# A change to a kernel

A Trainium2 kernel in raw Bass. Each change is traced through the code before it is run; then its result is given, and at the end why.

## The inputs

From the reference program:

~~~python
kernel_name = 'mk_lm_tower_d1_tok_ids768_r4_bd8a55'
~~~

The reference program's inputs, by name, type and shape:

~~~text
x: int32 [16, 128]
itok_BS_0_15: int32 [16, 128]
itok_BS_0_3: int32 [16, 128]
itok_BS_0_9999: int32 [16, 128]
itok_BS_0_2047: int32 [16, 128]
fside_BS_age_tau: float32 [16, 128]
fside_BS_delays_tau: float32 [16, 128]
L0_tok_word_table: float32 [8000, 192]
L0_tok_modalities_table: float32 [16, 192]
L0_tok_seg_table: float32 [4, 192]
L0_tok_npi_table: float32 [2500, 192]
L0_tok_posi_table: float32 [512, 192]
L0_tok_age_w: float32 [1, 191]
L0_tok_age_b: float32 [191]
L0_tok_age_w0: float32 [1, 1]
L0_tok_age_b0: float32 [1]
L0_tok_delay_w: float32 [1, 191]
L0_tok_delay_b: float32 [191]
L0_tok_delay_w0: float32 [1, 1]
L0_tok_delay_b0: float32 [1]
L0_tok_ln_gamma: float32 [192]
L0_tok_ln_beta: float32 [192]
L0_attn_qkv_w: float32 [576, 192]
L0_attn_qkv_b: float32 [576]
L0_attn_proj_w: float32 [192, 192]
L0_attn_proj_b: float32 [192]
L0_attn_q_norm_w: float32 [16]
L0_attn_k_norm_w: float32 [16]
L0_ffn_ln_w: float32 [192]
L0_ffn_w_router: float32 [192, 16]
L0_ffn_wi: float32 [16, 192, 768]
L0_ffn_wo: float32 [16, 768, 192]
~~~

## The kernel

This version passes the check below. Parts that the changes do not touch are left out, as marked.

~~~python
from contextlib import ExitStack
import concourse.bass as bass
from concourse import mybir
F32 = mybir.dt.float32
BF16 = mybir.dt.bfloat16
I32 = mybir.dt.int32
U32 = mybir.dt.uint32
ALU = mybir.AluOpType
ACT = mybir.ActivationFunctionType
AX = mybir.AxisListType.X
P = 128
NSEQ = 16
D = 192
HALF = D // 2
HEADS = 12
HD = D // HEADS
GROUPS = 3
CHUNKS = HEADS // GROUPS
HPAD = 32
NE = 16
CAP = 64
FF = 768
FC = FF // P
SLOTS = NSEQ * CAP
BT = P // 2
SPLIT = SLOTS // BT
NLISTS = NE * SPLIT
D2 = D - P
WI2 = FF // 2
WI_COLS = FF + WI2
WO_COLS = FC * D
WCOL = WI_COLS + WO_COLS
REST = (slice(D2, P), slice(0, D2))
REST_D = (slice(P, D), slice(0, D2))
GW = GROUPS * HPAD
MODAL_V, SEG_V, WORD_V, NPI_V, POS_V = 16, 4, 8000, 2500, 512
T2V = D - 1
NPAIR = NSEQ // 2
NBLK = NSEQ * P // BT + NE
NTILE = NBLK // 2
ROW = 2 * D + 1
BIG = float(1 << 20)
RSQRT_BITS = 1597463007.0
ROUND = 12582912.0
TWO_PI = 6.283185307179586
TWO_PI_HI = 6.28125
TWO_PI_LO = TWO_PI - TWO_PI_HI
# ... lines 48 to 56 stand in the diff
    with ctx:
        def sb(name, shape, dt=F32):
            return ctx.enter_context(nc.sbuf_tensor(name, shape, dt))
        sems = {}
        def sem(name):
            if name not in sems:
                sems[name] = ctx.enter_context(nc.semaphore("s_" + name))
            return sems[name]
        weights = sb("weights", [P, NE * WCOL])
        w_by_expert = weights[:, :].rearrange("p (e c) -> p e c", e=NE)
        shared = sb("shared", [P, SHARED])
        def carver(ap, start, end):
            at = [start]
            def carve(cols):
                a = at[0]
                at[0] += cols
# ... lines 73 to 90 stand in the diff
        pvT = [share_a(HEADS * HPAD) for _ in range(2)]
        nT = oT
# ... lines 93 to 100 stand in the diff
        o_sb = [share_a(D) for _ in range(2)]
        hid = share_b(FF)
        hidT = share_b(FC * P)
        res = [share_b(D) for _ in range(2)]
        gT = share_b(2 * P)
        grow = [share_b(ROW) for _ in range(4)]
        ident = sb("ident", [P, P])
        identb = sb("identb", [P, 3, P], BF16)
        guard16 = [sb(f"guard16{u}", [P, GW], BF16) for u in range(2)]
        guardT = [sb(f"guardT{u}", [GW, P], BF16) for u in range(2)]
        wrout = sb("wrout", [HALF, 2, NE])
        vectors = sb("vectors", [P, 7, D])
        t2v_w, t2v_b = vectors[:, 0:2, :], vectors[:, 2:4, :]
        gamma_bc, beta_bc, lnw_bc = (vectors[:, k, :] for k in (4, 5, 6))
        tau = sb("tau", [P, 2, NSEQ])
        ids = sb("ids", [P, NSEQ, 4], I32)
        pair_table = shared[0:MODAL_V * SEG_V, 0:2 * D]
        rawid = shared[:, 2 * D:2 * D + 5 * NSEQ].bitcast(I32).rearrange("p (k n) -> p k n", k=5)
        wrapped = shared[:, 2 * D + 5 * NSEQ:2 * D + 10 * NSEQ].rearrange("p (k n) -> p k n", k=5)
        qk_norm = sb("qk_norm", [GW, 2])
        qk_scale = sb("qk_scale", [GW, 1])
        mhalf = sb("mhalf", [P, 2])
        expert_iota = sb("expert_iota", [P, NE])
        token_iota = sb("token_iota", [P, NSEQ])
        pair_small = sb("small", [P, 2, 160])
        small = [pair_small[:, u, :] for u in range(2)]
        ms_qk = sb("ms_qk", [P, 2, 2 * HEADS])
        rs_qk = sb("rs_qk", [P, 2, 2 * HEADS])
        nr_qk = sb("nr_qk", [P, 2, 2 * HEADS])
        idx4 = [sb(f"idx4{u}", [P, 4], I32) for u in range(2)]
        slots = sb("slot_i", [P, 2], I32)
        slot_i = [slots[:, u:u + 1] for u in range(2)]
        tops = sb("top_i", [P, 2, 8], U32)
        top_i = [tops[:, u, :] for u in range(2)]
        onehot16 = [sb(f"onehot16{u}", [P, NE], BF16) for u in range(2)]
        total = sb("total", [P, NE])
        no_token = shared[:, 1152:1152 + P].bitcast(I32)
        tok_col = [sb(f"tok_col{u}", [P, 1], I32) for u in range(2)]
        list_edge = sb("list_edge", [P, SPLIT])
        plan = shared[:, 5888:6288]
        blk_idx = sb("blk_idx", [P, NTILE])
        blk_pen = sb("blk_pen", [P, NTILE])
        blk_col = sb("blk_col", [P, NTILE], I32)
        blk_entry = sb("blk_entry", [P, NTILE], I32)
        blk_token = sb("blk_token", [P, NTILE], I32)
        half_pos = sb("half_pos", [P, 1])
        low_half = sb("low_half", [P, 1])
        oidx = [sb(f"oidx{u}", [P, 1], I32) for u in range(2)]
        psum = [ctx.enter_context(nc.psum_tensor(f"psum{u}", [P, 4, 512], F32)) for u in range(2)]
        psum_s = [psum[u][:, 0:3, :] for u in range(2)]
        psum_m = [psum[u][:, 3, :] for u in range(2)]
        def cols(tile, start, n):
            return tile[:, start:start + n]
        def both(start):
            return pair_small[:, :, start]
        STATS, MV, RSTD1, MV2, RSTD2, MV3, RSTD3, SSQ, RSTDN = 0, 8, 10, 12, 14, 16, 18, 20, 22
        NMR1, NMR2, NMR3, STATS3, RSUM, TOP, NEGTOP, EXPS, ZSUM, ONEH, SCR = 24, 25, 26, 28, 72, 84, 92, 93, 109, 110, 126
        TOPF, PRIO, BASE, KEEP, DEST, SPLITNO = 144, 145, 146, 147, 148, 149
        pair_dram = nc.dram_tensor("pair_rows", [MODAL_V * SEG_V, D], F32).ap()
        rows = nc.dram_tensor("token_rows", [NSEQ * P, ROW], F32).ap()
        lists = nc.dram_tensor("expert_lists", [BT * NLISTS, 1], I32).ap()
        def freed(eng, semaphore, value):
            if not isinstance(value, int) or value > 0:
                eng.wait_ge(semaphore, value)
        def seqs(i):
            return [(u, 2 * i + u) for u in range(2)]
        def further(i):
            return not isinstance(i, int) or i + 3 < NPAIR
        def phase_a(start, eng, back, route):
            start()
            back(0, True, True, False)
            with eng.Fori(1, NPAIR - 3) as i:
                back(i, True, True, True)
            back(NPAIR - 3, True, True, True)
# ... lines 175 to 182 stand in the diff
        @block.sync
        def _(sp):
            def load(name, dst, src):
                sp.dma_start(dst, src).then_inc(sem(name), 16)
            load("raw_ids", rawid[:, :, :], t["ids"].rearrange("k p n -> p k n"))
            load("pair_parts", pair_table[:, 0:D], t["modal_table"].unsqueeze(1).broadcast_to([MODAL_V, SEG_V, D]))
            load("pair_parts", pair_table[:, D:2 * D], t["seg_table"].unsqueeze(0).broadcast_to([MODAL_V, SEG_V, D]))
            load("vectors", tau[:, :, :], t["taus"].rearrange("k p n -> p k n"))
            load("vectors", vectors[:, :, :], t["vectors"].partition_broadcast(P))
            sp.wait_ge(sem("pair_sum"), 1)
            load("pair_stored", pair_dram, pair_table[:, 0:D])
            load("const", wqkv[0:HALF, 0, :], t["qkv_wT"][0:HALF, :])
            load("const", wqkv[0:HALF + 1, 1, :], t["qkv_wT"][HALF:D + 1, :])
            load("const", wproj[0:HALF, 0, :], t["proj_wT"][0:HALF, :])
            load("const", wproj[0:HALF + 1, 1, :], t["proj_wT"][HALF:D + 1, :])
            load("const", wrout[:, :, :], t["w_router"].rearrange("(k p) f -> p k f", p=HALF))
# ... lines 199 to 244 stand in the diff
            sp.wait_ge(sem("scattered0"), 16 * (NTILE // 2))
            sp.wait_ge(sem("scattered1"), 16 * (NTILE // 2))
        @block.gpsimd
        def _(pool):
            turn = {name: pool.alloc_register("turn_" + name) for name in ("idx4", "rp", "dest")}
            for name, first in (("idx4", 9), ("rp", 1), ("dest", 1)):
                pool.reg_mov(turn[name], first)
            def arrived(name, value):
                if isinstance(value, int):
                    pool.wait_ge(sem(name), value)
                else:
                    pool.wait_ge(sem(name), turn[name])
                    pool.reg_add(turn[name], turn[name], 1)
            nc.gpsimd.memset(ident[:, :], 0.0).then_inc(sem("g"), 1)
            nc.gpsimd.memset(identb[:, :, :], 1.0).then_inc(sem("g"), 1)
            pool.wait_ge(sem("g"), 2)
            nc.gpsimd.affine_select(out=ident[:, :], in_=ident[:, :], compare_op=ALU.not_equal, fill=1.0,
                                    base=0, pattern=[[-1, P]], channel_multiplier=1).then_inc(sem("ident"), 1)
            nc.gpsimd.affine_select(out=identb[:, 2, :], in_=identb[:, 2, :], compare_op=ALU.is_equal, fill=0.0,
                                    base=0, pattern=[[-1, P]], channel_multiplier=1).then_inc(sem("ident"), 1)
            nc.gpsimd.affine_select(out=identb[:, 0, :], in_=identb[:, 0, :], compare_op=ALU.is_ge, fill=0.0,
                                    base=0, pattern=[[1, P]], channel_multiplier=-1).then_inc(sem("ident"), 1)
            nc.gpsimd.memset(mhalf[:, :], -0.5).then_inc(sem("g"), 1)
            nc.gpsimd.iota(expert_iota[:, :], [[1, NE]], base=0, channel_multiplier=0,
                           allow_small_or_imprecise_dtypes=True).then_inc(sem("ident"), 1)
            nc.gpsimd.iota(token_iota[:, :], [[P, NSEQ]], base=0, channel_multiplier=1,
                           allow_small_or_imprecise_dtypes=True).then_inc(sem("ident"), 1)
            nc.gpsimd.iota(list_edge[:, :], [[BT, SPLIT]], base=BT, channel_multiplier=0,
                           allow_small_or_imprecise_dtypes=True).then_inc(sem("ident"), 1)
            nc.gpsimd.iota(blk_idx[:, :], [[2, NTILE]], base=0, channel_multiplier=0,
                           allow_small_or_imprecise_dtypes=True).then_inc(sem("ident"), 1)
            G = nc.gpsimd
            def gather_tables(i, u):
                n = 2 * i + u
                freed(pool, sem("summed"), 2 * i)
                G.tensor_copy(idx4[u][:, :], ids[:, bass.ds(n, 1), :].rearrange("p a k -> p (a k)")).then_inc(sem("idx4"), 1)
                arrived("idx4", n + 1)
                for k, table in enumerate((t["word_table"], t["npi_table"], t["posi_table"], pair_dram)):
                    if k == 3 and isinstance(i, int) and n == 0:
                        pool.wait_ge(sem("pair_stored"), 16)
                    G.indirect_dma_start(
                        out=terms[u][:, k * D:(k + 1) * D], out_offset=None, in_=table,
                        in_offset=bass.IndirectOffsetOnAxis(ap=idx4[u][:, k:k + 1], axis=0),
                    ).then_inc(sem(f"gathered{u}"), 16)
            def power(i, src, made, done):
                pool.wait_ge(sem(made), i + 1)
                G.tensor_tensor(both(src[1]), both(src[0]), mhalf[:, :], ALU.pow).then_inc(sem(done), 1)
            def embed(i):
                power(i, (MV + 1, RSTD1), "var1", "rstd1")
            def scale_shift(i):
                for u, n in seqs(i):
                    h = h_all[:, bass.ds(n * D, D)]
                    pool.wait_ge(sem("ident"), 7)
                    pool.wait_ge(sem("ln1a"), n + 1)
                    G.tensor_tensor(h, h, gamma_bc, ALU.mult).then_inc(sem("ln1b"), 1)
                for u, n in seqs(i):
                    h = h_all[:, bass.ds(n * D, D)]
                    pool.wait_ge(sem("ident"), 7)
                    pool.wait_ge(sem("ln1b"), n + 1)
                    G.tensor_tensor(h, h, beta_bc, ALU.add).then_inc(sem("h"), 1)
            def unrouted(i, u):
                n = 2 * i + u
                arrived("rp", n + 1)
                G.tensor_scalar(x2[u], row[u][:, 0:D], row[u][:, 2 * D:2 * D + 1], None, ALU.mult).then_inc(sem("rp_n"), 1)
                pool.wait_ge(sem("rp_n"), n + 1)
                G.tensor_tensor(x2[u], x2[u], row[u][:, D:2 * D], ALU.add).then_inc(sem("out0"), 1)
            def enlist(i, u):
                if u == 0:
                    arrived("dest", i + 1)
                G.indirect_dma_start(
                    out=lists, out_offset=bass.IndirectOffsetOnAxis(ap=slot_i[u], axis=0),
                    in_=tok_col[u][:, :], in_offset=None, bounds_check=BT * NLISTS - 1, oob_is_err=False,
                ).then_inc(sem("listed"), 16)
            def start():
                for i in range(2):
                    for u in range(2):
                        gather_tables(i, u)
                    embed(i)
                    if i == 0:
                        pool.wait_ge(sem("vectors"), 32)
# ... lines 325 to 334 left out
            def back(i, with_front, with_tok, with_route):
# ... lines 336 to 351 left out
                for u, n in seqs(i):
                    pool.wait_ge(sem("x2"), n + 1)
                    G.tensor_tensor(row[u][:, D:2 * D], x2[u], h1[u], ALU.add).then_inc(sem("base"), 1)
# ... lines 355 to 358 left out
            pool.wait_ge(sem("listed"), 16 * NSEQ)
            def list_tile(q):
                pool.wait_ge(sem("blk_entry"), 1)
                G.indirect_dma_start(
                    out=blk_token[:, q:q + 1], out_offset=None, in_=lists,
                    in_offset=bass.IndirectOffsetOnAxis(ap=blk_entry[:, q:q + 1], axis=0),
                ).then_inc(sem(f"blk_token{q % 4}"), 16)
            def gather_rows(q):
                pool.wait_ge(sem(f"blk_token{q % 4}"), 16 * (q // 4 + 1))
                G.indirect_dma_start(
                    out=grow[q % 4], out_offset=None, in_=rows,
                    in_offset=bass.IndirectOffsetOnAxis(ap=blk_token[:, q:q + 1], axis=0),
                ).then_inc(sem(f"rows{q % 4}"), 16)
            def scatter(q):
                pool.wait_ge(sem("res"), q + 1)
                G.indirect_dma_start(
                    out=out, out_offset=bass.IndirectOffsetOnAxis(ap=oidx[q % 2][:, :], axis=0),
                    in_=res[q % 2], in_offset=None, bounds_check=NSEQ * P - 1, oob_is_err=False,
# ... lines 377 to 379 left out
            pool.wait_ge(sem("out_plain"), 32 * (NSEQ - 2))
# ... lines 381 to 394 left out
        def _(act):
# ... lines 396 to 398 left out
            def sines(i):
                for u, n in seqs(i):
                    r = turns[u].rearrange("p (k d) -> p k d", k=2)
                    a = terms[u][:, 4 * D:6 * D].rearrange("p (k d) -> p k d", k=2)
                    act.wait_ge(sem("reduced"), n + 1)
                    S.activation(a[:, :, 0:T2V], r[:, :, 0:T2V], ACT.Sin).then_inc(sem("sin"), 1)
            def ln1(i):
                for u, n in seqs(i):
                    h = h_all[:, bass.ds(n * D, D)]
                    act.wait_ge(sem("nmr1"), i + 1)
                    normalize(h, h, u, RSTD1, NMR1).then_inc(sem("ln1a"), 1)
            def attn_in(i):
                for u, n in seqs(i):
                    act.wait_ge(sem("nmr2"), i + 1)
                    freed(act, sem("p_xT"), 2 * i)
                    normalize(xn[u], h_all[:, bass.ds(n * D, D)], u, RSTD2, NMR2).then_inc(sem("xn"), 1)
# ... lines 415 to 422 left out
            def values(i, u):
# ... lines 424 to 426 left out
                S.copy(v_aug[u].rearrange("p (h d) -> p h d", d=HPAD)[:, :, 0:HD],
                       psum_s[u][:, 1, 0:D].rearrange("p (h d) -> p h d", d=HD)).then_inc(sem("v"), 1)
            def copy_pv(i, u):
                act.wait_ge(sem("p_pv"), 2 * i + u + 1)
                S.copy(pvT[u], psum_m[u][:, 0:HEADS * HPAD]).then_inc(sem("pvT"), 1)
# ... lines 432 to 443 left out
            def exp_logits(i):
                for u, n in seqs(i):
                    act.wait_ge(sem("negtop"), i + 1)
                    act.wait_ge(sem("topi"), n + 1)
                    S.activation(cols(small[u], EXPS, NE), psum_m[u][:, LG:LG + NE], ACT.Exp,
# ... lines 449 to 473 left out
            def back(i, with_front, with_tok, with_route):
# ... lines 475 to 505 left out
                for u, n in seqs(i):
                    act.wait_ge(sem("nmr3"), i + 1)
                    freed(act, sem("out_plain"), 64 * i)
                    normalize(x2[u], h1[u], u, RSTD3, NMR3).then_inc(sem("x2"), 1)
                for u, n in seqs(i):
                    act.wait_ge(sem("x2"), n + 1)
                    S.activation(o_sb[u], x2[u], ACT.Square, accum_out=cols(small[u], SSQ + 1, 1)).then_inc(sem("ssq"), 1)
# ... lines 513 to 515 left out
            hid_ps = psum[0][:, 0:2, 0:WI2]
            hidT_ps = psum[1][:, 0:2, :].rearrange("p b c -> p (b c)")[:, 0:FC * P]
# ... lines 518 to 526 left out
            for u, n in seqs(NPAIR - 1):
# ... lines 528 to 530 left out
                act.dma_start(rows[n * P:(n + 1) * P, :], row[u]).then_inc(sem("rows_last"), 16)
            for u, n in seqs(NPAIR - 1):
                act.wait_ge(sem("out0"), n + 1)
                act.dma_start(out[n * P:(n + 1) * P, :], x2[u]).then_inc(sem("out_last"), 16)
# ... lines 535 to 545 left out
        def _(dve):
# ... lines 547 to 549 left out
            for u in range(2):
                for tile in (xT[u], oT[u]):
                    V.memset(tile[HALF:HALF + 1, :], 1.0).then_inc(sem("ones"), 1)
                V.memset(v_aug[u].rearrange("p (h d) -> p h d", d=HPAD)[:, :, HD:HD + 1], 1.0).then_inc(sem("ones"), 1)
                V.memset(v_aug[u].rearrange("p (h d) -> p h d", d=HPAD)[:, :, HD + 1:HPAD], 0.0).then_inc(sem("ones"), 1)
# ... lines 555 to 557 left out
            tables = list(enumerate((WORD_V, NPI_V, POS_V, MODAL_V, SEG_V)))
            for k, rows in tables:
                V.tensor_scalar(wrapped[:, k, :], rawid[:, k, :], 0.0, float(rows), ALU.is_lt, ALU.mult).then_inc(sem("wrap"), 1)
            for k, rows in tables:
                dve.wait_ge(sem("wrap"), k + 1)
                V.tensor_tensor(wrapped[:, k, :], wrapped[:, k, :], rawid[:, k, :], ALU.add).then_inc(sem("wrap"), 1)
            for k, rows in tables:
                dve.wait_ge(sem("wrap"), len(tables) + k + 1)
                V.tensor_scalar(wrapped[:, k, :], wrapped[:, k, :], 0.0, float(rows - 1), ALU.max, ALU.min).then_inc(sem("wrap"), 1)
# ... lines 567 to 581 left out
            def reduce_args(i):
                a = [terms[u][:, 4 * D:6 * D].rearrange("p (k d) -> p k d", k=2) for u in range(2)]
                for u, n in seqs(i):
                    freed(dve, sem("summed"), 2 * i)
                    for k in range(2):
                        V.scalar_tensor_tensor(a[u][:, k, :], t2v_w[:, k, :], tau[:, k, bass.ds(n, 1)], t2v_b[:, k, :],
                                               ALU.mult, ALU.add).then_inc(sem("arg"), 1)
                r = [turns[u].rearrange("p (k d) -> p k d", k=2) for u in range(2)]
# ... lines 590 to 596 left out
            def reduce_args_on(i):
                a = [terms[u][:, 4 * D:6 * D].rearrange("p (k d) -> p k d", k=2) for u in range(2)]
                r = [turns[u].rearrange("p (k d) -> p k d", k=2) for u in range(2)]
# ... lines 600 to 627 left out
            def h_of(u, n):
                return h_all[:, bass.ds(n * D, D)]
            def sum_terms(i):
                for u, n in seqs(i):
                    dve.wait_ge(sem("sin"), n + 1)
                    dve.wait_ge(sem(f"gathered{u}"), 64 * (i + 1))
                    V.tensor_tensor(terms[u][:, 0:3 * D], terms[u][:, 0:3 * D], terms[u][:, 3 * D:6 * D], ALU.add).then_inc(sem("added0"), 1)
                for u, n in seqs(i):
                    dve.wait_ge(sem("added0"), n + 1)
                    V.tensor_tensor(terms[u][:, 0:D], terms[u][:, 0:D], terms[u][:, D:2 * D], ALU.add).then_inc(sem("added1"), 1)
                for u, n in seqs(i):
                    dve.wait_ge(sem("added1"), n + 1)
                    V.tensor_tensor(h_of(u, n), terms[u][:, 0:D], terms[u][:, 2 * D:3 * D], ALU.add).then_inc(sem("summed"), 1)
                variance(i, h_of, "summed", "var1", STATS, MV, LN_EPS, "1")
# ... lines 642 to 644 left out
            def head_norm(i):
# ... lines 646 to 661 left out
                for u, n in seqs(i):
                    V.tensor_tensor(qk_pad[u].rearrange("p (h d) -> p h d", d=HPAD)[:, :, 0:HD],
                                    psum_s[u][:, 0, 0:2 * D].rearrange("p (h d) -> p h d", d=HD),
                                    rs_qk[:, u, :].unsqueeze(2).broadcast_to([P, 2 * HEADS, HD]), ALU.mult).then_inc(sem("qk"), 1)
            def guard(i, u):
                dve.wait_ge(sem("p_guard"), 2 * i + u + 1)
                V.tensor_reduce(guard16[u][:, :].rearrange("p (g c) -> p g c", c=HPAD)[:, :, 0:CHUNKS],
                                psum_s[u].rearrange("p g (c m) -> p g c m", m=P), AX,
                                ALU.max).then_inc(sem("guard"), 1)
            def attended(i, u):
                n = 2 * i + u
                pv = psum_m[u][:, 0:HEADS * HPAD].rearrange("p (h d) -> p h d", d=HPAD)
                dve.wait_ge(sem("p_pvback"), n + 1)
                freed(dve, sem("ssq"), 2 * i)
                V.reciprocal(cols(small[u], RSUM, HEADS), pv[:, :, HD]).then_inc(sem("rsum"), 1)
                dve.wait_ge(sem("rsum"), n + 1)
                V.tensor_tensor(o_sb[u].rearrange("p (h d) -> p h d", d=HD), pv[:, :, 0:HD],
                                cols(small[u], RSUM, HEADS).unsqueeze(2).broadcast_to([P, HEADS, HD]),
# ... lines 680 to 686 left out
            def experts_in(i):
                dve.wait_ge(sem("ssq"), 2 * i + 2)
                V.tensor_scalar(both(SSQ), both(SSQ + 1), 1.0 / D, RMS_EPS, ALU.mult, ALU.add).then_inc(sem("ssq_e"), 1)
                for u, n in seqs(i):
                    dve.wait_ge(sem("rstdn"), i + 1)
                    freed(dve, sem("out_plain"), 64 * i)
                    V.scalar_tensor_tensor(row[u][:, 0:D], x2[u], cols(small[u], RSTDN, 1), lnw_bc,
                                           ALU.mult, ALU.mult).then_inc(sem("normed"), 1)
            def choose(i):
                for u, n in seqs(i):
# ... lines 697 to 701 left out
                    V.max(cols(small[u], TOP, 8), psum_m[u][:, LG:LG + NE]).then_inc(sem("top"), 1)
                dve.wait_ge(sem("top"), 2 * i + 2)
                V.tensor_scalar(both(NEGTOP), both(TOP), -1.0, None, ALU.mult).then_inc(sem("negtop"), 1)
                for u, n in seqs(i):
                    s = small[u]
                    V.max_index(top_i[u], cols(s, TOP, 8), psum_m[u][:, LG:LG + NE]).then_inc(sem("topi"), 1)
# ... lines 708 to 710 left out
                for u, n in seqs(i):
                    V.tensor_scalar(cols(small[u], ONEH, NE), expert_iota[:, :], cols(small[u], TOPF, 1), None, ALU.is_equal).then_inc(sem("oneh"), 1)
                for u, n in seqs(i):
                    dve.wait_ge(sem("oneh"), n + 1)
                    V.tensor_copy(onehot16[u][:, :], cols(small[u], ONEH, NE)).then_inc(sem("oneh16"), 1)
            def place(i):
                for u, n in seqs(i):
                    s = small[u]
                    dve.wait_ge(sem("zsum"), n + 1)
                    V.reciprocal(row[u][:, 2 * D:2 * D + 1], cols(s, ZSUM, 1)).then_inc(sem("rp"), 1)
                    freed(dve, sem("listed"), 32 * i)
                    V.tensor_copy(tok_col[u][:, :], token_iota[:, bass.ds(n, 1)]).then_inc(sem("tokcol"), 1)
                    dve.wait_ge(sem("p_prio"), n + 1)
                    V.scalar_tensor_tensor(cols(s, SCR, NE), psum_m[u][:, LG + NE:LG + 2 * NE], 1.0, cols(s, ONEH, NE), ALU.mult, ALU.mult,
                                           accum_out=cols(s, PRIO, 1)).then_inc(sem("prio"), 1)
                    dve.wait_ge(sem("total"), n + 1)
                    V.scalar_tensor_tensor(cols(s, EXPS, NE), total[:, :], 1.0, cols(s, ONEH, NE), ALU.mult, ALU.mult,
                                           accum_out=cols(s, BASE, 1)).then_inc(sem("basep"), 1)
                    V.scalar_tensor_tensor(total[:, :], psum_m[u][:, LG + 2 * NE:LG + 3 * NE], float(CAP), total[:, :],
# ... lines 730 to 749 left out
            def start():
                reduce_args(0)
                reduce_args_on(0)
                sum_terms(0)
                shift(0, MV, RSTD1, NMR1, "1")
                second_norm(0)
                reduce_args(1)
                reduce_args_on(1)
                dve.wait_ge(sem("const"), 16 * N_CONST)
                V.scalar_tensor_tensor(qk_scale[:, :], qk_norm[:, 0:1], HD ** -0.5, qk_norm[:, 1:2], ALU.mult, ALU.mult).then_inc(sem("qk_scale"), 1)
                dve.wait_ge(sem("zeros"), 2)
                head_norm(0)
                sum_terms(1)
                shift(1, MV, RSTD1, NMR1, "1")
                dve.wait_ge(sem("zeros"), 4)
                guard(0, 0)
                guard(0, 1)
                second_norm(1)
                reduce_args(2)
                reduce_args_on(2)
            def route(i):
                choose(i)
                place(i)
            def back(i, with_front, with_tok, with_route):
                if with_tok:
                    sum_terms(i + 2)
                if with_route:
                    choose(i - 1)
                if with_tok:
                    shift(i + 2, MV, RSTD1, NMR1, "1")
                if with_route:
                    place(i - 1)
                if with_front:
                    head_norm(i + 1)
                attended(i, 0)
                attended(i, 1)
                if further(i):
                    reduce_args(i + 3)
                if with_tok:
                    second_norm(i + 2)
                if with_front:
                    guard(i + 1, 0)
                residual(i)
                shift(i, MV3, RSTD3, NMR3, "3")
                if with_front:
                    guard(i + 1, 1)
                if further(i):
                    reduce_args_on(i + 3)
                experts_in(i)
            phase_a(start, dve, back, route)
            steps = [0]
            def planned(ins):
                steps[0] += 1
                ins.then_inc(sem("plan"), 1)
                dve.wait_ge(sem("plan"), steps[0])
            dve.wait_ge(sem("total"), NSEQ + 1)
            dve.wait_ge(sem("halves"), 3)
            big, big2 = (shared[:, 4608 + 512 * k:4608 + 512 * k + NTILE * NE].rearrange("p (j e) -> p j e", e=NE) for k in range(2))
            nb, cum, ones = (cols(plan, a, NE) for a in (16, 32, 48))
            nth, ej, before, within, length, late = (cols(plan, 112 + 32 * a, NTILE) for a in range(6))
            over_k = shared[:, 5632:5632 + NE * SPLIT].rearrange("p (e k) -> p e k", k=SPLIT)
            def over(v):
                return v.unsqueeze(1).broadcast_to([P, NTILE, NE])
            planned(V.memset(ones, 1.0))
            planned(V.scalar_tensor_tensor(over_k, total[:, :].unsqueeze(2).broadcast_to([P, NE, SPLIT]), BT + 0.5,
                                           list_edge[:, :].unsqueeze(1).broadcast_to([P, NE, SPLIT]), ALU.add, ALU.is_gt))
            planned(V.tensor_reduce(nb, over_k, AX, ALU.add))
            planned(V.tensor_tensor_scan(cum, ones, nb, 0.0, ALU.mult, ALU.add))
            planned(V.tensor_scalar(nth, blk_idx[:, :], 1.0, cum[:, NE - 1:NE], ALU.add, ALU.min))
            planned(V.tensor_tensor(big, over(cum), nth.unsqueeze(2).broadcast_to([P, NTILE, NE]), ALU.is_lt))
            planned(V.tensor_reduce(ej, big, AX, ALU.add))
            planned(V.tensor_scalar(blk_col[:, :], ej, float(WCOL), None, ALU.mult))
            planned(V.tensor_tensor(big2, big, over(nb), ALU.mult))
            planned(V.tensor_reduce(before, big2, AX, ALU.add))
            planned(V.scalar_tensor_tensor(within, nth, 1.0, before, ALU.subtract, ALU.subtract))
            planned(V.scalar_tensor_tensor(length, ej, float(SPLIT), within, ALU.mult, ALU.add))
            planned(V.tensor_scalar(late, half_pos[:, 0:1].broadcast_to([P, NTILE]), float(NLISTS), None, ALU.mult))
            V.tensor_tensor(blk_entry[:, :], length, late, ALU.add).then_inc(sem("blk_entry"), 1)
            def take_weights(q, part):
                lo, hi = ((0, WI_COLS), (WI_COLS, WCOL))[part]
# ... lines 830 to 836 stand in the diff
            def columns(q):
                return [dve.value_load(blk_col[k * BT:k * BT + 1, q:q + 1], min_val=0, max_val=(NE - 1) * WCOL) for k in range(2)]
            def result(q):
                dve.wait_ge(sem(f"blk_token{q % 4}"), 16 * (q // 4 + 1))
                if q >= 2:
                    dve.wait_ge(sem(f"scattered{q % 2}"), 16 * (q // 2))
                V.tensor_tensor(oidx[q % 2][:, :], blk_token[:, q:q + 1], blk_pen[:, q:q + 1], ALU.add).then_inc(sem("oidx"), 1)
                dve.wait_ge(sem("b_y"), q + 1)
                dve.wait_ge(sem("oidx"), q + 1)
                g = grow[q % 4]
# ... lines 847 to 853 stand in the diff
            planned(V.tensor_tensor(big2, big, over(total[:, :]), ALU.mult))
            planned(V.tensor_reduce(length, big2, AX, ALU.add))
            planned(V.tensor_scalar(within, within, float(BT), half_pos[:, 0:1], ALU.mult, ALU.add))
            planned(V.tensor_tensor(within, within, length, ALU.is_ge))
            planned(V.tensor_tensor(late, blk_idx[:, :], nth, ALU.is_ge))
            planned(V.tensor_tensor(within, within, late, ALU.add))
            planned(V.tensor_scalar(blk_pen[:, :], within, BIG, None, ALU.mult))
            take_weights(0, 1)
            for q in range(NTILE):
                if q + 1 < NTILE:
                    at = columns(q + 1)
                    take_weights(q + 1, 0)
                if q >= 1:
                    result(q - 1)
                if q + 1 < NTILE:
                    take_weights(q + 1, 1)
            result(NTILE - 1)
        @block.tensor
        def _(pe):
            T = nc.tensor
            def halves(dst, src, done):
                T.transpose(dst(0), src[:, 0:HALF], ident[:, :])
                T.transpose(dst(1), src[:, HALF:D], ident[:, :]).then_inc(sem(done), 1)
            def over_d(dst, xt, w, start, width, bias):
                k1 = HALF + 1 if bias else HALF
                T.matmul(dst, xt[0:HALF, 0:P], w[0:HALF, 0, start:start + width], start=True, stop=False)
                return T.matmul(dst, xt[0:k1, P:2 * P], w[0:k1, 1, start:start + width], start=False, stop=True)
            def k_pad(u):
                return qk_pad[u][:, HEADS * HPAD:]
            def turn_x(i, u):
                pe.wait_ge(sem("xn"), 2 * i + u + 1)
                freed(pe, sem("probs"), 2 * i + u - 1)
                halves(lambda k: psum_s[u][0:HALF, 2, k * P:(k + 1) * P], xn[u], "p_xT")
            def qkv(i, u):
                pe.wait_ge(sem("xT"), 2 * i + u + 1)
                over_d(psum_s[u][:, 0, 0:2 * D], xT[u], wqkv, 0, 2 * D, True)
                over_d(psum_s[u][:, 1, 0:D], xT[u], wqkv, 2 * D, D, True).then_inc(sem("p_qkv"), 1)
            def turn_qk(i, u):
                n = 2 * i + u
                pe.wait_ge(sem("qk"), n + 1)
                for c in range(CHUNKS):
                    last = T.transpose(psum_s[u][0:GW, 2, c * P:(c + 1) * P], k_pad(u)[:, c * GW:(c + 1) * GW], ident[:, :])
                last.then_inc(sem("p_kT"), 1)
                pe.wait_ge(sem("v"), n + 1)
                for c in range(CHUNKS):
                    last = T.transpose(psum_s[u][0:GW, 1, c * P:(c + 1) * P], qk_pad[u][:, c * GW:(c + 1) * GW], ident[:, :])
                last.then_inc(sem("p_qT0"), 1)
            def guard_scores(i, u):
                n = 2 * i + u
                pe.wait_ge(sem("kT"), n + 1)
                pe.wait_ge(sem("qT"), n + 1)
                for h in range(HEADS):
                    c, g = divmod(h, GROUPS)
                    rows_ = slice(g * HPAD, g * HPAD + HD)
                    last = T.matmul(psum_s[u][:, g, c * P:(c + 1) * P], qT[u][rows_, c * P:(c + 1) * P],
                                    kT[u][rows_, c * P:(c + 1) * P], start=True, stop=True)
                last.then_inc(sem("p_guard"), 1)
            def turn_guard(i, u):
                pe.wait_ge(sem("guard"), 2 * i + u + 1)
                freed(pe, sem("h1"), 2 * i + u - 1 if not isinstance(i, int) or i else 0)
                T.matmul(psum_m[u][0:GW, 2 * P:3 * P], guard16[u][:, :], identb[:, 2, :], start=True, stop=True).then_inc(sem("p_guardT"), 1)
            def scores_T(i, u):
                pe.wait_ge(sem("guard"), 2 * i + u + 1)
                for h in range(HEADS):
                    c, g = divmod(h, GROUPS)
                    rows_ = slice(g * HPAD, g * HPAD + HD)
                    T.matmul(psum_s[u][:, g, c * P:(c + 1) * P], kT[u][rows_, c * P:(c + 1) * P],
                             qT[u][rows_, c * P:(c + 1) * P], start=c == 0, stop=False)
            def subtract_guard(i, u):
                pe.wait_ge(sem("guardT"), 2 * i + u + 1)
                for h in range(HEADS):
                    c, g = divmod(h, GROUPS)
                    at, rows_ = g * HPAD + c, slice(g * HPAD, g * HPAD + CHUNKS)
                    last = T.matmul(psum_s[u][:, g, c * P:(c + 1) * P], identb[rows_, 2, at:at + 1].broadcast_to([CHUNKS, P]),
                                    guardT[u][rows_, :], start=False, stop=c == CHUNKS - 1)
                last.then_inc(sem("p_sT"), 1)
            def attend(i, u):
                pe.wait_ge(sem("probs"), 2 * i + u + 1)
                freed(pe, sem("total"), 2 * i + 1 if not isinstance(i, int) or i else 0)
                for h in range(HEADS):
                    c, g = divmod(h, P // HPAD)
                    at = (h % GROUPS * CHUNKS + h // GROUPS) * P
                    last = T.matmul(psum_m[u][g * HPAD:(g + 1) * HPAD, c * P:(c + 1) * P], v_aug[u][:, h * HPAD:(h + 1) * HPAD],
                                    probsT[u][:, at:at + P], start=True, stop=True)
                last.then_inc(sem("p_pv"), 1)
            def turn_pv(i, u):
                pe.wait_ge(sem("pvT"), 2 * i + u + 1)
                for c in range(HEADS * HPAD // P):
# ... lines 942 to 949 left out
            def turn_n(i, u):
                pe.wait_ge(sem("normed"), 2 * i + u + 1)
                halves(lambda k: psum_m[u][0:HALF, (2 + k) * P:(3 + k) * P], row[u], "p_nT")
            def logits(i, u):
                pe.wait_ge(sem("nT"), 2 * i + u + 1)
                over_d(psum_m[u][:, LG:LG + NE], nT[u], wrout, 0, NE, False).then_inc(sem("p_logit"), 1)
            def places(i, u):
# ... lines 957 to 959 left out
                T.matmul(psum_m[u][:, LG + NE:LG + 2 * NE], identb[:, 0, :], onehot16[u][:, :], start=True, stop=True)
                T.matmul(psum_m[u][:, LG + 2 * NE:LG + 3 * NE], identb[:, 1, :], onehot16[u][:, :], start=True, stop=True).then_inc(sem("p_prio"), 1)
# ... lines 962 to 1013 left out
            hid_ps = psum[0][:, 0:2, 0:WI2]
            hidT_ps = psum[1][:, 0:2, :].rearrange("p b c -> p (b c)")[:, 0:FC * P]
            def turn_rows(q):
                pe.wait_ge(sem(f"rows{q % 4}"), 16 * (q // 4 + 1))
                g, to = grow[q % 4], psum[0][:, 2, :]
                T.transpose(to[:, 0:P], g[:, 0:P], ident[:, :])
                T.transpose(to[:, P:2 * P], g[:, D2:D], ident[:, :]).then_inc(sem("b_gT"), 1)
            def hidden(q):
                pe.wait_ge(sem("gT"), q + 1)
                pe.wait_ge(sem("wi_now"), 2 * q + 2)
                for b in range(2):
                    for k in range(2):
                        T.matmul(hid_ps[k * BT:(k + 1) * BT, b, :], gT[:, b * P + k * BT:b * P + (k + 1) * BT],
                                 w_now[q % 2][k][:, b * WI2:(b + 1) * WI2], start=True, stop=False)
                for b in range(2):
                    for k in range(2):
                        at = (1 - b) * P + k * BT
                        last = T.matmul(hid_ps[k * BT:(k + 1) * BT, b, :], gT[REST[b], at:at + BT],
                                        w_now[q % 2][k][REST[b], FF:WI_COLS], start=False, stop=True)
                last.then_inc(sem("b_hid"), 1)
            def turn_hid(q):
                pe.wait_ge(sem("hid"), q + 1)
                for c in range(FC):
                    last = T.transpose(hidT_ps[:, c * P:(c + 1) * P], hid[:, c * P:(c + 1) * P], ident[:, :])
                last.then_inc(sem("b_hidT"), 1)
            def output(q):
# ... lines 1040 to 1042 left out
                for c in range(FC):
                    for k in range(2):
                        last = T.matmul(psum[q % 2][k * BT:(k + 1) * BT, 3, 0:D], hidT[:, c * P + k * BT:c * P + (k + 1) * BT],
                                        w_now[q % 2][k][:, WI_COLS + c * D:WI_COLS + (c + 1) * D], start=c == 0, stop=c == FC - 1)
# ... lines 1047 to 1056 left out
def kernel(**inputs):
# ... lines 1058 to 1063 left out
    qk_norm = np.zeros((GROUPS, HPAD, 2), a["L0_attn_q_norm_w"].dtype)
    qk_norm[:, :HD, 0] = a["L0_attn_q_norm_w"]
    qk_norm[:, :HD, 1] = a["L0_attn_k_norm_w"]
    arrays = {
# ... lines 1068 to 1081 left out
        "wi": a["L0_ffn_wi"],
        "wo": a["L0_ffn_wo"],
# ... lines 1084 to 1088 left out
    out = nc.dram_tensor("tower_out", [NSEQ * P, D], F32, kind="ExternalOutput").ap()
    tower_kernel(nc, t, out)
    r = run_bass_kernel_spmd(nc, [arrays], core_ids=[0])
    return r.results[0]["tower_out"].reshape(NSEQ, P, D)
~~~

## The check

Each version is built for the chip and then run in the instruction-level simulator with its race detector on. The run must end, and the outputs must be finite and agree with the reference within bounds. A version can fail by a data race, a semaphore race, a deadlock, NaN or inf, wrong values, a read of memory that it has not written, or a refusal by the build. The simulator fills memory that was never written with NaN and refuses most reads of bytes that still belong to an earlier tile. The race detector takes semaphore waits and drains, with what follows from them, as order. Queue order serves between TensorE's matmuls and transposes, except in the row-tile case below; on another engine it does not order a compute instruction's write after an earlier compute instruction's read, whatever the distance. It also counts as data races, when nothing orders them, two engines on one PSUM bank and 32-partition quadrant, reads included; two matmuls from different row tiles of one tiling mode into one bank and quadrant; and two Pool instructions in which different Q7 cores both read or both write the same 16 partitions, the cores being counted from each operand's start partition. A wait on an engine's compute instruction covers its earlier compute instructions. Most reads of SBUF or PSUM bytes last written under another tensor's name are refused, padding included.

## Change 1, to the kernel above

~~~diff
--- before.py
+++ after.py
@@ -48,9 +48,10 @@
 PI_BELOW = 3.1415925
 LN_EPS, NORM_EPS, RMS_EPS = 1e-12, 1e-5, 1e-6
 SHARED = 13188
-ARENA_FIRST = 9
-WCOL_SPARE = 3072
-ARENA_SPARE = 384
+ARENA_FIRST = 12
+WI_PARTS = 4
+WO_PARTS = 3
+PARTS = WI_PARTS + WO_PARTS
 def tower_kernel(nc, t, out):
     assert NBLK == 48 and NTILE == 24
     ctx = ExitStack()
@@ -73,18 +74,14 @@
                 assert at[0] <= end, (at[0], end)
                 return ap[:, a:a + cols]
             return carve
-        arena = carver(weights, ARENA_FIRST * WCOL + ARENA_SPARE, NE * WCOL)
+        arena = carver(weights, ARENA_FIRST * WCOL, NE * WCOL)
         share_a = carver(shared, 0, SHARED)
         share_b = carver(shared, 0, SHARED)
-        terms = [arena(6 * D) for _ in range(2)]
-        turns = [arena(2 * D) for _ in range(2)]
-        xn = [arena(D) for _ in range(2)]
         xT = [arena(2 * P) for _ in range(2)]
         squares = [arena(2 * D) for _ in range(2)]
         qk_pad = [arena(2 * HEADS * HPAD) for _ in range(2)]
         kT = [arena(CHUNKS * P) for _ in range(2)]
         qT = [arena(CHUNKS * P) for _ in range(2)]
-        arena(WCOL_SPARE)
         v_aug = [arena(HEADS * HPAD) for _ in range(2)]
         h_all = arena(NSEQ * D)
         oT = [arena(2 * P) for _ in range(2)]
@@ -93,8 +90,11 @@
         probsT = [share_a(HEADS * P) for _ in range(2)]
         wqkv = share_a(2 * 3 * D)[0:HALF + 1, :].rearrange("p (k f) -> p k f", k=2)
         wproj = share_a(2 * D)[0:HALF + 1, :].rearrange("p (k f) -> p k f", k=2)
+        terms = [share_a(6 * D) for _ in range(2)]
+        turns = [share_a(2 * D) for _ in range(2)]
+        xn = [share_a(D) for _ in range(2)]
         w_now = [[share_b(WCOL) for _ in range(2)] for _ in range(2)]
-        share_a(4 * WCOL - 4992 - HEADS * HPAD)
+        share_a(4 * WCOL - 4992 - HEADS * HPAD - 2 * 9 * D)
         row = [share_a(ROW) for _ in range(2)]
         h1 = [share_a(D) for _ in range(2)]
         x2 = [share_a(D) for _ in range(2)]
@@ -175,8 +175,8 @@
             back(NPAIR - 2, True, False, True)
             back(NPAIR - 1, False, False, True)
             route(NPAIR - 1)
-        EARLY = 3
-        assert ARENA_FIRST - EARLY == NPAIR - 2
+        BEHIND = ((3, 4), (5, 6), (7,), (8, 9), (10,), (11,))
+        assert [0, 1, 2] + [e for b in BEHIND for e in b] == list(range(ARENA_FIRST))
         N_CONST = 6
         LG = 0
         block = ctx.enter_context(nc.Block())
@@ -199,46 +199,52 @@
             load("const", qk_norm[:, :], t["qk_norm"])
             sp.wait_ge(sem("zeroed"), 1)
             load("lists0", lists.rearrange("(p q) o -> p (q o)", p=P), no_token)
-            def load_expert(e):
-                loaded = sem(f"weights{e}")
-                for b in range(2):
+            def load_part(e, k, done):
+                if k < WI_PARTS:
+                    b, rest = divmod(k, 2)
                     f = slice(b * WI2, (b + 1) * WI2)
-                    sp.dma_start(w_by_expert[:, e, f], t["wi"][e][b * D2:b * D2 + P, f]).then_inc(loaded, 16)
-                    sp.dma_start(w_by_expert[REST[b], e, FF:WI_COLS],
-                                 t["wi"][e][REST_D[b], f]).then_inc(loaded, 16)
-                sp.dma_start(w_by_expert[:, e, WI_COLS:WCOL].rearrange("p (k f) -> p k f", k=FC),
-                             t["wo"][e].rearrange("(k p) f -> p k f", p=P)).then_inc(loaded, 16)
-            def load_expert_at(e):
-                at = e * WCOL
-                for b in range(2):
-                    f = slice(b * WI2, (b + 1) * WI2)
-                    sp.dma_start(weights[:, bass.ds(at + b * WI2, WI2)],
-                                 t["wi"][bass.ds(e, 1), b * D2:b * D2 + P, f].rearrange("o p f -> p (o f)")).then_inc(sem("weights"), 16)
-                    sp.dma_start(weights[REST[b], bass.ds(at + FF, WI2)],
-                                 t["wi"][bass.ds(e, 1), REST_D[b], f].rearrange("o p f -> p (o f)")).then_inc(sem("weights"), 16)
-                sp.dma_start(weights[:, bass.ds(at + WI_COLS, WO_COLS)].rearrange("p (k f) -> p k f", k=FC),
-                             t["wo"][bass.ds(e, 1), :, :].rearrange("o (k p) f -> p (o k) f", p=P)).then_inc(sem("weights"), 16)
-            def store_and_load(i, experts):
+                    if rest:
+                        part = sp.dma_start(w_by_expert[REST[b], e, FF:WI_COLS], t["wi"][e][REST_D[b], f])
+                    else:
+                        part = sp.dma_start(w_by_expert[:, e, f], t["wi"][e][b * D2:b * D2 + P, f])
+                else:
+                    k -= WI_PARTS
+                    c = FC // WO_PARTS
+                    part = sp.dma_start(
+                        w_by_expert[:, e, WI_COLS + k * c * D:WI_COLS + (k + 1) * c * D].rearrange("p (k f) -> p k f", k=c),
+                        t["wo"][e][k * c * P:(k + 1) * c * P, :].rearrange("(k p) f -> p k f", p=P))
+                part.then_inc(sem(done), 16)
+            def load_early(e):
+                for k in range(PARTS):
+                    before = e * PARTS + k
+                    if before > 0:
+                        sp.wait_ge(sem("weights"), 16 * before)
+                    load_part(e, k, "weights")
+            def load_late(e):
+                for k in range(PARTS):
+                    before = (e - ARENA_FIRST) * PARTS + k
+                    if before >= 2:
+                        sp.wait_ge(sem(f"late{before % 2}"), 16 * (before // 2))
+                    load_part(e, k, f"late{before % 2}")
+            def store(i):
                 for u, n in seqs(i):
                     sp.wait_ge(sem("out0"), n + 1)
-                    sp.dma_start(out[bass.ds(n * P, P), :], x2[u]).then_inc(sem("out_plain"), 16)
-                    sp.dma_start(rows[bass.ds(n * P, P), :], row[u]).then_inc(sem("out_plain"), 16)
-                for e in experts:
-                    load_expert_at(e)
-            sp.wait_ge(sem("xn"), 2)
-            for e in range(EARLY):
-                load_expert_at(e)
-            with sp.Fori(0, ARENA_FIRST - EARLY) as i:
-                store_and_load(i, [i + EARLY])
-            sp.wait_ge(sem("summed"), NSEQ)
-            load_expert(ARENA_FIRST)
-            store_and_load(NPAIR - 2, [])
+                    sp.dma_start(out[n * P:(n + 1) * P, :], x2[u]).then_inc(sem("out_plain"), 16)
+                    sp.dma_start(rows[n * P:(n + 1) * P, :], row[u]).then_inc(sem("out_plain"), 16)
+            sp.wait_ge(sem("summed"), 2)
+            for e in range(3):
+                load_early(e)
+            for i in range(NPAIR - 2):
+                store(i)
+                for e in BEHIND[i]:
+                    load_early(e)
+            store(NPAIR - 2)
             sp.wait_ge(sem("p_sT"), NSEQ)
-            for e in range(ARENA_FIRST + 1, NE - 2):
-                load_expert(e)
+            load_late(12)
+            load_late(13)
             sp.wait_ge(sem("p_logit"), NSEQ)
-            load_expert(NE - 2)
-            load_expert(NE - 1)
+            load_late(14)
+            load_late(15)
             sp.wait_ge(sem("out_plain"), 32 * (NSEQ - 2))
             sp.wait_ge(sem("rows_last"), 32)
             sp.wait_ge(sem("out_last"), 32)
@@ -830,7 +836,9 @@
                 if q >= 2:
                     dve.wait_ge(sem(("b_hid", "b_y")[part]), q - 1)
                 for e in range(max(2 * q, ARENA_FIRST), min(2 * q + 2, NE)):
-                    dve.wait_ge(sem(f"weights{e}"), 80)
+                    parts = (e - ARENA_FIRST + 1) * PARTS
+                    dve.wait_ge(sem("late0"), 16 * ((parts + 1) // 2))
+                    dve.wait_ge(sem("late1"), 16 * (parts // 2))
                 for k in range(2):
                     V.tensor_copy(w_now[q % 2][k][:, lo:hi], weights[:, bass.ds(at[k] + lo, hi - lo)]).then_inc(
                         sem(("wi_now", "wo_now")[part]), 1)
@@ -847,7 +855,7 @@
                 V.scalar_tensor_tensor(res[q % 2], psum[q % 2][:, 3, 0:D], g[:, 2 * D:2 * D + 1], g[:, D:2 * D],
                                        ALU.mult, ALU.add).then_inc(sem("res"), 1)
             dve.wait_ge(sem("blk_entry"), 1)
-            dve.wait_ge(sem("weights"), 80 * ARENA_FIRST)
+            dve.wait_ge(sem("weights"), 16 * PARTS * ARENA_FIRST)
             at = columns(0)
             take_weights(0, 0)
             planned(V.tensor_tensor(big, over(expert_iota[:, :]), ej.unsqueeze(2).broadcast_to([P, NTILE, NE]), ALU.is_equal))
~~~

### Trace

1. Hunks in order.
 - Constants: `ARENA_FIRST` goes 9 to 12, the spares go, and `WI_PARTS`, `WO_PARTS` and `PARTS` = 7 come in.
 - Carving: the arena starts at 12*WCOL, and `terms`, `turns` and `xn` leave it.
 - Shared: those three are carved from `shared` after `wproj`, and the filler shrinks by 2*9*D.
 - `BEHIND` replaces `EARLY`.
 - SP: loads are cut into 7 parts on `weights`, `late0` and `late1`, loops are unrolled, stores are static, and the start wait changes from `xn` to `summed`. The waits on `summed` >= 16 and on `xn` >= 2 go.
 - DVE: `take_weights` waits on `late0`/`late1`, and the early total becomes 16*PARTS*12.

2. Arena space. WCOL = 1152 + 1152 = 2304. The arena is 27648 to 36864, 9216 columns. Contents: xT 512, squares 768, qk_pad 1536, kT 1024, qT 1024, v_aug 768, h_all 3072, oT 512, in total 9216. It fits exactly. Neither tensor's size changes, so SBUF use does not grow.

3. Shared space. pvT is 0-768, probsT to 3840, wqkv to 4992, wproj to 5376. The new pieces are terms 5376-7680, turns 7680-8448 and xn 8448-8832. The filler is 9216 - 4992 - 384 - 3456 = 384, so `row` still starts at 9216, and h1, x2 and o_sb keep their columns.

4. Does anything live early in shared 5376-8832? `pair_table` is 0-384, `rawid` 384-464, `wrapped` 464-544, `no_token` 1152-1280. None overlaps. `wqkv` and `wproj` end at 5376. The printed early phase is clear. Left-out lines 535-545, 547-549, 555-557 and 567-581 decide nothing that the printed names show.

5. What of the late tenants there? big2 is 5120-5504, over_k 5632-5888, plan 5888-6288, and w_now[1] 4608-9216, all written by DVE. Before the first of them stands `dve.wait_ge(sem("total"), NSEQ + 1)`.
 - terms: the gathers are awaited through `gathered{u}` >= 64*(i+1), ACT's Sin through `sin`. DVE's own reads end with `summed`, which the variance step names as its wait.
 - turns: ACT's last read carries `sin`, which DVE waited on.
 - xn: the last reader is PE `turn_x(7)`. `place` waits `p_prio` >= 16 on later PE work before the last `total`, and a wait on PE covers its earlier instructions.
 So every new overlap is ordered. All are views of `shared`, so no byte is read under another tensor's name.

6. Early weights: experts 0-11 take columns 0-27648, and the arena begins at 27648. No printed view sits below, so neither the removed `xn` >= 2 wait nor the `summed` >= 16 wait before expert 9 guards anything now. terms had been in expert 9's columns; it has moved.

7. Late experts against the tenants.
 - Expert 12 is 27648-29952: xT, squares, qk_pad[0], 256 columns of qk_pad[1].
 - Expert 13 is 29952-32256: rest of qk_pad, kT, qT[0], part of qT[1].
 Both follow `p_sT` >= 16. The last qkv, turn_qk and score matmuls are PE instructions at or before that one. squares lay at 25088-25856 before, in experts 10 and 11, also behind `p_sT`; its consumers in `head_norm` lead to `qk`, on which PE waits before `p_sT`, though the lines themselves are partly left out.
 - Expert 14 is 32256-34560: end of qT[1], v_aug, start of h_all.
 - Expert 15 is 34560-36864: rest of h_all, oT.
 Both follow `p_logit` >= 16. The last logits read nT = oT, attend read v_aug much earlier, and the residual's h_all read precedes `x2`, `normed` and `p_nT`. Closed.

8. Part shapes. k=0 and 2: [128, 384] from rows b*64 to b*64+128. k=1: partitions 64-127 from rows 128-191, columns 0-383. k=3: partitions 0-63 from rows 0-63, columns 384-767. They equal the old transfers. For wo c = 6//3 = 2: part 0 has columns 1152-1536 and rows 0-255, part 1 1536-1920 and 256-511, part 2 1920-2304 and 512-767. The `(k p) f -> p k f` order with p=128 puts chunk c at WI_COLS + c*D, as `output` reads it. The non-leading dimensions stay within a partition's row.

9. Can different increments meet a wait on `weights`? Part 0 has none, part 1 waits 16, part 7 waits 112, part 83 waits 1328. One is in flight at a time, so each value means exactly the parts before. DVE waits 16*7*12 = 1344 = 84*16, the full sum. Closed.

10. `late0` and `late1`. Parts 0 and 1 go at once on separate semaphores. Part 2 waits late0 >= 16, part 3 late1 >= 16, part 14 (expert 14's first) late0 >= 112, part 27 late1 >= 208. Each waits for every earlier part of its own semaphore, so no two in flight share one; the Trainium skill (DMA: Bandwidth & Descriptors) warns about just that sharing. DVE: e=12 has parts=7, hence 64 and 48, four even and three odd parts. e=13 gives 112 and 112, e=14 176 and 160, e=15 224 and 224. Part 8 could raise late0 above 64 only after SP saw 64. Closed.

11. Does a tile read an expert not awaited? nb is at least 1 (64.5 > 64 for an empty expert), so block j has an expert <= j. Tile q needs experts <= 2q+1. q=0 to 5 reach at most 11, early; q=6 awaits 12 and 13; q=7 awaits 14 and 15; q=8 to 23 run an empty loop after those. DVE had waited for the early total before `take_weights(0, 0)`. Closed.

12. Deadlock? SP waits `summed` >= 2 from DVE's `sum_terms(0)`, which needs no store. Store i needs out0 >= 2i+2. `out_plain` 64*i asks only for pairs below i. Weight loads between stores wait only on DMAs already issued. BEHIND has six entries for i=0 to 5 and lists 3 to 11, so the assert holds. store(6) precedes the `p_sT` wait and itself waits out0 >= 14; pair 7 then needs 448, all issued. Stores number 14*2, so `out_plain` ends at 448 = 32*14.

13. Weighing: the riskiest new access is DVE's planning and w_now[1] writes over the moved terms, turns and xn, closed by the wait on `total` and the `p_prio`, `sin` and `gathered` waits before it. Next is the load of expert 12 over squares and qk_pad, closed by `sp.wait_ge(sem("p_sT"), NSEQ)`. Counts, columns and semaphore totals agree. The remaining doubt is in left-out lines only; the forecast is a pass.

Verdict before the run: it passes the check (chance of passing: 88 in 100).

### Result

The version passed the check.

## Why change 1 passed

A near version failed with a semaphore race:

~~~text
SemaphoreRace: SP (I-281) waits for semaphore $113 s_weights12 >= 16, which can be met by SP (I-278) (incremented it to 16) and also by SP (I-279) (incremented it to 32): on hardware the wait may pass after either.
~~~

From that version to this one:

~~~diff
--- before.py
+++ after.py
@@ -223,7 +223,8 @@
             def load_late(e):
                 for k in range(PARTS):
-                    if k >= 2:
-                        sp.wait_ge(sem(f"weights{e}"), 16 * (k - 1))
-                    load_part(e, k, f"weights{e}")
+                    before = (e - ARENA_FIRST) * PARTS + k
+                    if before >= 2:
+                        sp.wait_ge(sem(f"late{before % 2}"), 16 * (before // 2))
+                    load_part(e, k, f"late{before % 2}")
             def store(i):
                 for u, n in seqs(i):
@@ -836,5 +837,7 @@
                     dve.wait_ge(sem(("b_hid", "b_y")[part]), q - 1)
                 for e in range(max(2 * q, ARENA_FIRST), min(2 * q + 2, NE)):
-                    dve.wait_ge(sem(f"weights{e}"), 16 * PARTS)
+                    parts = (e - ARENA_FIRST + 1) * PARTS
+                    dve.wait_ge(sem("late0"), 16 * ((parts + 1) // 2))
+                    dve.wait_ge(sem("late1"), 16 * (parts // 2))
                 for k in range(2):
                     V.tensor_copy(w_now[q % 2][k][:, lo:hi], weights[:, bass.ds(at[k] + lo, hi - lo)]).then_inc(
~~~

Likeliest break: the late expert loads, which keep two DMAs in flight. The message agrees with the Trainium skill (DMA: Bandwidth & Descriptors), which advises one semaphore per in-flight slot, because completions of two DMAs on one semaphore can fill each other's count.

In the near version parts 0 and 1 both raised `weights12`, and part 2 waited for `16 * (k - 1)` = 16. The message has I-281 waiting for 16, met by I-278 or I-279; these are likely parts 2, 0 and 1.

The passing version sends each part to `late{before % 2}` and first waits for `16 * (before // 2)`, the sum of all earlier parts on that semaphore. Part 2 needs late0 at 16, part 3 late1 at 16, part 27 late1 at 208. So each semaphore has at most one DMA in flight, across experts too.

`take_weights` then asks for exact sums: 64 and 48 for expert 12, 112 and 112, 176 and 160, 224 and 224. `load_early` waits for every earlier part, its last wait being 83 * 16 = 1328, and DVE waits for the full 84 * 16 = 1344.

In the near version DVE still waited for `16 * PARTS` = 112, the full sum per expert, so the ambiguous wait only paced SP. Harm on a chip was not run.

The trace in hindsight. Step 10 decided it: it ran the parity and sums of `late0` and `late1` and found one DMA in flight on each. Its numbers recount correctly, as do the arena's 9216 columns and the early total of 1344.

Step 6 is false in "terms had been in expert 9's columns": the old arena began at 9 * 2304 + 384 = 21120, so `terms` filled 21120-23424, and its last 384 columns lay in expert 10, which starts at 23040. The conclusion stands, since `terms` has left the arena.

Steps 4 and 7 rested partly on left-out lines, such as the readers of `squares` in `head_norm`; the simulator pass settles those doubts for the simulator.

To carry over. When DMA loads are split into parts with two in flight, check that every increment a wait does not count is ordered after the wait or after the increments it counts. One semaphore per in-flight slot, with each wait equal to the sum of all earlier parts on it, gives that, including where one group of loads runs into the next.
